# A change to a kernel

A Trainium2 kernel in raw Bass. Each change is traced through the code before it is run; then its result is given, and at the end why.

## The inputs

The reference program's inputs, by name, type and shape:

~~~text
x: float32 [256, 512]
src: int32 [4096]
dst: int32 [4096]
edge_weight: float32 [4096]
L0_gnn_weight: float32 [512, 512]
L0_gnn_bias: float32 [512]
L0_mix_Wq: float32 [512, 512]
L0_mix_bq: float32 [512]
L0_mix_Wk: float32 [512, 512]
L0_mix_bk: float32 [512]
L0_mix_Wv: float32 [512, 512]
L0_mix_bv: float32 [512]
L0_mix_Wp: float32 [512, 512]
L0_mix_bp: float32 [512]
L0_ffn_r_w1: float32 [512, 128]
L0_ffn_r_b1: float32 [128]
L0_ffn_r_w2: float32 [128, 3]
L0_ffn_r_b2: float32 [3]
L0_ffn_wq0: float32 [512, 512]
L0_ffn_wk0: float32 [512, 512]
L0_ffn_wv0: float32 [512, 512]
L0_ffn_wo0: float32 [512, 512]
L0_ffn_wq1: float32 [512, 512]
L0_ffn_wk1: float32 [512, 256]
L0_ffn_wv1: float32 [512, 256]
L0_ffn_wo1: float32 [512, 512]
L0_ffn_wq2: float32 [512, 512]
L0_ffn_wk2: float32 [512, 64]
L0_ffn_wv2: float32 [512, 64]
L0_ffn_wo2: float32 [512, 512]
L1_gnn_Wm: float32 [512, 256]
L1_gnn_bm: float32 [256]
L1_gnn_W1: float32 [512, 128]
L1_gnn_b1: float32 [128]
L1_gnn_gamma: float32 [128]
L1_gnn_beta: float32 [128]
L1_gnn_W2: float32 [128, 512]
L1_gnn_b2: float32 [512]
L1_mix_Wq: float32 [512, 512]
L1_mix_Wk: float32 [512, 512]
L1_mix_Wv: float32 [512, 512]
L1_mix_Wo: float32 [512, 512]
L1_mix_omega_q: float32 [64, 64]
L1_mix_omega_k: float32 [64, 64]
L1_ffn_router_w1: float32 [128, 512]
L1_ffn_router_b1: float32 [128]
L1_ffn_router_w2: float32 [8, 128]
L1_ffn_router_b2: float32 [8]
L1_ffn_norm_s_w: float32 [512]
L1_ffn_norm_s_b: float32 [512]
L1_ffn_norm_t_w: float32 [512]
L1_ffn_norm_t_b: float32 [512]
L1_ffn_sp_in_w: float32 [4, 1536, 512]
L1_ffn_sp_in_b: float32 [4, 1536]
L1_ffn_sp_out_w: float32 [4, 512, 512]
L1_ffn_sp_out_b: float32 [4, 512]
L1_ffn_tq_w: float32 [4, 512, 512]
L1_ffn_tq_b: float32 [4, 512]
L1_ffn_tk_w: float32 [4, 512, 512]
L1_ffn_tk_b: float32 [4, 512]
L1_ffn_tv_w: float32 [4, 512, 512]
L1_ffn_tv_b: float32 [4, 512]
L1_ffn_tp_w: float32 [4, 512, 512]
L1_ffn_tp_b: float32 [4, 512]
L1_ffn_cross_in_w: float32 [1536, 512]
L1_ffn_cross_in_b: float32 [1536]
L1_ffn_cross_out_w: float32 [512, 512]
L1_ffn_cross_out_b: float32 [512]
L1_ffn_norm_mlp_w: float32 [512]
L1_ffn_norm_mlp_b: float32 [512]
L1_ffn_mlp_w1: float32 [2048, 512]
L1_ffn_mlp_b1: float32 [2048]
L1_ffn_mlp_w2: float32 [512, 2048]
L1_ffn_mlp_b2: float32 [512]
~~~

## The kernel

This version passes the check below. Parts that the changes do not touch are left out, as marked.

~~~python
from contextlib import ExitStack
import numpy as np
import concourse.bass as bass
from concourse import mybir
ALU = mybir.AluOpType
ACT = mybir.ActivationFunctionType
AX = mybir.AxisListType
F32 = mybir.dt.float32
BF16 = mybir.dt.bfloat16
I32 = mybir.dt.int32
F32R = mybir.dt.float32r
P = 128
N = 256
D = 512
H = 8
NT = N // P
DC = D // P
HP = H // 2
# ... lines 19 to 29 left out
FC = 4 * D // P
# ... lines 31 to 34 left out
RAW = 12
# ... lines 36 to 55 left out
def pair_of(p):
    return [2 * p, 2 * p + 1] if 0 <= p < HP else []
def meanwhile(a, p):
    jobs = MEANWHILE.get(a, [])
    return jobs[0:2] if p == HP else jobs[2:] if p == HP + 1 else []
def both(*names):
    return [f"{n}.{t}" for n in names for t in range(2)]
# ... lines 63 to 83 stand in the diff
SPLIT_SCORES = ["ffn", "sp", "cr"]
LAST_JOB = {w: f"{w}.1" for w in WEIGHTS} | {"graph": "g.out.1"}
LAST_JOB |= {f"up_{i}": f"up.{2 * i + 1}" for i in range(4)} | {f"down_{i}": "down.1" for i in range(4)}
ROW_DONE = {"mix_k": "mix_k.1", "mix_v": "mix_v.1", "gnn": "mix_p.1", "mix_p": "mix_p.1", "graph_in": "g.hid",
            "graph_out": "g.out.1", "sp_v": "sp_v.1", "tm_v": "tm_v.1", "cr_v": "cr_v.1", "cr_o": "cr_o.1",
# ... lines 89 to 91 left out
def ring():
    first, width, holds, n = [], [], [], 0
# ... lines 94 to 104 left out
RING_AT, RING_WIDTH, RING_HOLDS = ring()
def loads_until(n):
    return sum(RING_HOLDS[m] is not None for m in range(n % RAW, n + 1, RAW))
def held_last(n):
    return next((RING_HOLDS[m] for m in range(n - RAW, -1, -RAW) if RING_HOLDS[m] is not None), None)
LOW_ON_VECTOR = [4 * WEIGHTS.index(w) + c for w, cs in (("mix_v", (1, 3)), ("mix_q", (1, 3)), ("ffn_q", (2, 3)),
# ... lines 111 to 117 stand in the diff
    with ExitStack() as ctx:
        def sb(name, shape, dt=F32):
            return ctx.enter_context(nc.sbuf_tensor(name, shape, dt))
        def sem(name):
            return ctx.enter_context(nc.semaphore(name))
# ... lines 123 to 129 left out
        XT = [sb(f"XT{i}", [P, DC, N], F32R) for i in range(2)]
        with ExitStack() as counting:
            hot_odd = counting.enter_context(nc.sbuf_tensor("hot_odd", [P, EG, 4, N], F32R))
        XT2 = [sb(f"XT2{i}", [P, DC, N], F32R) for i in range(2)]
        OT = [sb(f"OT{i}", [P, DC, N], F32R) for i in range(2)]
        zT = [sb(f"zT{i}", [P, N], F32R) for i in range(2)]
        Q = sb("Q", [P, DC, N])
        K = sb("K", [P, DC, N])
        V = sb("V", [P, NT, HP, P + 1])
        O = sb("O", [P, NT, D])
        with ExitStack() as early:
            PR = early.enter_context(nc.sbuf_tensor("PR", [P, 4, NT * N], F32))
            PT = early.enter_context(nc.sbuf_tensor("PT", [P, 4, NT * N], F32))
# ... lines 143 to 149 left out
        big2 = sb("big2", [P, 1024])
# ... lines 151 to 154 left out
        ident = sb("ident", [P, P])
# ... lines 156 to 161 left out
        scol = sb("scol", [P, 3 * DC])
# ... lines 163 to 184 left out
        psum_ = sb("psum_", [P, H, NT])
        rprob = sb("rprob", [P, NT, H])
# ... lines 187 to 209 left out
        msg = XT2
        SP, TM = XT, XT2
# ... lines 212 to 215 left out
        banks = [ctx.enter_context(nc.psum_tensor(f"bank{i}", [P, 512], F32)) for i in range(8)]
        acc = banks[6:8]
# ... lines 218 to 222 left out
        split_high = sem("split_high")
        split_low = sem("split_low")
        q_high, q_low, k_high = sem("q_high"), sem("q_low"), sem("k_high")
        row_loaded = [sem(f"row_loaded{i}") for i in range(ROWS)]
        full = [sem(f"bank_full{i}") for i in range(ROTATING)]
        read = [sem(f"bank_read{i}") for i in range(ROTATING)]
        acc_full, acc_read = sem("acc_full"), sem("acc_read")
        x_loaded = [sem(f"x_loaded{t}") for t in range(NT)]
        edges_loaded, params_loaded = sem("edges_loaded"), sem("params_loaded")
        scol_loaded, tcol_loaded = sem("scol_loaded"), sem("tcol_loaded")
        consts = sem("consts")
        gate_max, gate_neg, gate_exp = sem("gate_max"), sem("gate_neg"), sem("gate_exp")
        hots_src, hots_squared, hots_weighted = sem("hots_src"), sem("hots_squared"), sem("hots_weighted")
        weight_parts, hots_copied = sem("weight_parts"), sem("hots_copied")
        hots_plain, hots_scaled = sem("hots_plain"), sem("hots_scaled")
        hots_used, counts_full, sums_full = sem("hots_used"), sem("counts_full"), sem("sums_full")
        dst_ready, sq_ready, row_sum, pool_read = sem("dst_ready"), sem("sq_ready"), sem("row_sum"), sem("pool_read")
        ln_var, ln_rstd, ln_out = sem("ln_var"), sem("ln_rstd"), sem("ln_out")
        biases_added, graph_biased = sem("biases_added"), sem("graph_biased")
# ... lines 242 to 248 stand in the diff
        def bank(job):
            return banks[TURN[job][1]]
        def filled(eng, job):
            eng.wait_ge(full[TURN[job][1]], TURN[job][0] + 1)
        def stored(eng, job):
            eng.wait_ge(read[TURN[job][1]], TURN[job][0] + 1)
        def full_of(job):
            return full[TURN[job][1]]
        def read_of(job):
            return read[TURN[job][1]]
        def quarter(w, c):
            return 4 * WEIGHTS.index(w) + c
        def low_ready(eng, k):
            if k in LOW_ON_VECTOR:
                eng.wait_ge(low_done[1], LOW_ON_VECTOR.index(k) + 1)
            else:
                eng.wait_ge(low_done[0], LOW_ON_POOL.index(k) + 1)
        def raw(k, choice=None):
            at = RING_AT[k] % RAW
# ... lines 268 to 270 left out
        def parts(k):
            i, c = divmod(k, 4)
            return wh[:, i % SPLIT, c, :], wl[:, i % SPLIT, c, :]
        def high_out(eng, job):
            eng.wait_ge(high_taken, HIGH.index(job) + 1)
# ... lines 276 to 288 left out
        def row(name):
            return rslot[:, BIAS_ROWS.index(name) % ROWS, :]
        def column(name, i=0):
            return col[:, COLS[name][0] + i:COLS[name][0] + i + 1]
        def by_pair(ap):
            return ap.rearrange("p (h n) -> p h n", h=HP)
        def token(t):
            return slice(t * P, (t + 1) * P)
        block = ctx.enter_context(nc.Block())
        @block.sync
        def _(sp):
            for t in range(NT):
                sp.dma_start(X[:, t, :], x[t * P:(t + 1) * P, :]).then_inc(x_loaded[t], 16)
            index = {}
            def load_row(name):
                i = BIAS_ROWS.index(name)
# ... lines 305 to 314 left out
            def load_quarter(w, c, choice=0):
                family, part = (w.split("_") + [""])[:2]
# ... lines 317 to 372 left out
        def _(pe):
            mm, transpose = nc.tensor.matmul, nc.tensor.transpose
            def take(job):
                turn, b = TURN[job]
                if turn:
                    pe.wait_ge(read[b], turn)
                return banks[b]
            def keep_warm(n, ps=acc[0]):
                for _ in range(n):
                    mm(ps[:, 0:P], ident[:, :], ident[:, :], start=True, stop=True)
# ... lines 383 to 391 left out
            def with_low(ps, w, src, t):
                for c in range(DC):
                    last = mm(ps[:, :], src[1][:, c, token(t)], parts(quarter(w, c))[0], start=False, stop=c == DC - 1)
                last.then_inc(full_of(f"{w}.{t}"), 1)
# ... lines 396 to 420 left out
            def per_token(w, src, t, turned=None):
                if turned:
                    high_out(pe, f"{turned}.{t}")
                ps = take(f"{w}.{t}")
                with_high(ps, w, src, t)
                if turned:
                    stored(pe, f"{turned}.{t}")
                with_low(ps, w, src, t)
            LAG = 2
            def both_tiles(w, src):
                pss = [take(f"{w}.{t}") for t in range(NT)]
                for c in range(DC + LAG):
# ... lines 433 to 442 left out
                    high, low = parts(quarter(w, b))
# ... lines 444 to 448 left out
            def routed_halves(w, src, high, low):
                pss = [take(f"{w}.{j}") for j in range(2)]
                def passes(c, w_part, x_part, begin=False, end=False):
                    for j in range(2):
# ... lines 453 to 456 left out
                        if end:
                            last.then_inc(full_of(f"{w}.{j}"), 1)
                high(0)
                for c in range(FETCHED):
                    pe.wait_ge(high_done, quarter(w, c) + 1)
# ... lines 462 to 468 left out
                high(1)
                low(1)
                for c in range(FETCHED, DC):
                    pe.wait_ge(high_done, quarter(w, c) + 1)
                    passes(c, 0, 0)
# ... lines 474 to 486 stand in the diff
                for i in range(2):
                    high(i)
                    for j in range(2):
                        features_with_high(pss[j], w, src, j, (2 * i, 2 * i + 1), i == 0)
                for i in range(2):
                    low(i)
                    if i == 0:
                        for j in range(2):
                            features_with_low(pss[j], w, src, j, (0, 1))
                for j in range(2):
                    features_with_low(pss[j], w, src, j, (2, 3)).then_inc(full_of(jobs[j]), 1)
            def two_chunks(prefix, src, n):
                pss = [take(f"{prefix}.{j}") for j in range(2)]
                for t in range(NT):
                    pe.wait_ge(ln_out, 2 * n + t + 1)
                    for j in range(2):
                        for f in range(2):
                            at = f * N + t * P
# ... lines 505 to 556 left out
            def linear_products(name, qphi, first):
                if name == "per":
                    keep_warm(5)
                pe.wait_ge(phi_ready, first + 4)
# ... lines 561 to 563 left out
                for t in range(NT):
                    for p in range(HP):
                        at = t * H + 2 * p
                        last = mm(ps[:, at:at + 2], qphi[:, p, token(t)], KS[:, p, :], start=True, stop=True)
                last.then_inc(full_of(f"{name}.den"), 1)
                for t in range(NT):
                    ps = take(f"{name}.num.{t}")
                    for p in range(HP):
                        last = mm(ps[:, token(p)], qphi[:, p, token(t)], KV[:, p, :], start=True, stop=True)
                    last.then_inc(full_of(f"{name}.num.{t}"), 1)
# ... lines 574 to 585 stand in the diff
            def router_hidden(n):
                pe.wait_ge(params_loaded, 16 * 7)
                pe.wait_ge(pool_read, 3 + n)
                ps = take(f"r{n}.hid")
                for c in range(DC):
                    last = mm(ps[:, 0:1], router_w[:, n, token(c)], pool_c[:, c:c + 1], start=c == 0, stop=c == DC - 1)
                last.then_inc(full_of(f"r{n}.hid"), 1)
            def router_logits(n):
# ... lines 594 to 596 left out
                mm(ps[0:1, 0:b - a], hid_c[:, :], col[:, a:b], start=True, stop=True)\
                    .then_inc(full_of(f"r{n}.out"), 1)
            def attention(name, behind_first_scores):
                a, causal = ATTENTIONS.index(name), name == "tm"
                def scores(pair):
# ... lines 602 to 608 left out
                    pss = [take(f"{name}.s{h}") for h in pair]
# ... lines 610 to 612 left out
                    if not causal:
                        for t in range(NT):
                            at, last_tile = slice(t * N, (t + 1) * N), t == NT - 1
                            for q, k in ((0, 0), (0, 1), (1, 0)):
                                for i in range(2):
                                    last = mm(pss[i][:, at], halves_of(QR[q], token(t))[i],
                                              halves_of(KR[k], slice(None))[i], start=t == q == k == 0, stop=q == 1,
                                              skip_group_check=True)
                                    if last_tile and q == 1:
                                        last.then_inc(full_of(f"{name}.s{pair[i]}"), 1)
# ... lines 623 to 627 left out
                    for i in range(2):
                        for t in range(NT):
                            last = mm(pss[i][:, t * N + t * P:t * N + (t + 1) * P], ident16[:, :], mask16[:, :],
                                      start=False, stop=True, skip_group_check=True)
                        last.then_inc(full_of(f"{name}.s{pair[i]}"), 1)
# ... lines 633 to 654 stand in the diff
                    if p == 0:
                        behind_first_scores()
                    for job in meanwhile(name, p):
# ... lines 658 to 676 stand in the diff
            transpose(take("gateT")[:, 0:P], gmax[:, 0:1].broadcast_to([P, P]), ident[:, :])\
                .then_inc(full_of("gateT"), 1)
            keep_warm(24)
            to_features("xT0", XN, LN_IN0)
# ... lines 681 to 717 left out
            for t in range(NT):
# ... lines 719 to 721 left out
                last.then_inc(full_of(f"adj.{t}"), 1)
# ... lines 723 to 729 left out
            def turned_whole(i):
                for t in range(NT):
                    stored(pe, f"xT1.{t}")
            routed_halves("ffn_q", XT, lambda i: None, turned_whole)
            for j in range(2):
                per_feature("ffn_k", XT, j)
            pe.wait_ge(att_ready, 1)
# ... lines 737 to 745 stand in the diff
            ps = take("g.feat")
            for t in range(NT):
                high_out(pe, f"xT2.{t}")
                for c in range(DC):
                    for i, part in enumerate(graph_w(c * N, N)):
                        mm(ps[:, t * N:(t + 1) * N], XT[0][:, c, token(t)], part, start=t == c == i == 0, stop=False,
                           skip_group_check=True)
# ... lines 753 to 759 left out
                    turn_tile("xT2", XN, LN_IN1, 1)
# ... lines 761 to 825 left out
            keep_warm(8)
            routed_halves("sp_q", XT, lambda i: pe.wait_ge(split_high, 1 + i), lambda i: pe.wait_ge(split_low, 2 + i))
            for j in range(2):
                per_feature("sp_k", XT, j)
# ... lines 830 to 852 stand in the diff
            fresh_features("up_0", ["up.0", "up.1"], XT, lambda i: pe.wait_ge(split_high, 9 + i),
                           lambda i: stored(pe, f"xT4.{i}"))
            for j in range(2, FC // 2):
                per_feature(f"up_{j // 2}", XT, j, f"up.{j}")
            for t in range(NT):
# ... lines 858 to 865 left out
                last.then_inc(full_of(f"down.{t}"), 1)
        @block.vector
        def _(dve):
            v = nc.vector
            steps = [0]
            def link(ins):
                steps[0] += 1
                ins.then_inc(dve_step, 1)
                dve.wait_ge(dve_step, steps[0])
# ... lines 875 to 903 left out
            def weight_low(w):
                for c in range(DC):
                    k = quarter(w, c)
                    if k in LOW_ON_VECTOR:
                        dve.wait_ge(high_done, k + 1)
                        hi, lo = parts(k)
                        v.tensor_tensor(lo, raw(k), hi.bitcast(F32), ALU.subtract).then_inc(low_done[1], 1)
            def turned_low(prefix, pair, t):
                job = f"{prefix}.{t}"
                high_out(dve, job)
                v.tensor_tensor(pair[1][:, :, token(t)], bank(job)[:, :].rearrange("p (c n) -> p c n", c=DC),
                                pair[0][:, :, token(t)].bitcast(F32), ALU.subtract).then_inc(read_of(job), 1)
# ... lines 916 to 919 left out
            def value_row(t, name):
                job = f"{name}.{t}"
                filled(dve, job)
                v.tensor_tensor(V[:, t, :, 0:P], by_pair(bank(job)[:, :]), by_pair(row_there(name)), ALU.add)\
                    .then_inc(read_of(job), 1)
# ... lines 925 to 943 left out
            def by_head(ap):
                return ap.rearrange("p (h d) -> p h d", h=H)
# ... lines 946 to 962 left out
            def route(n, k, groups):
                w = k * groups
                a, b = (0, K0) if n == 0 else (K0, K0 + 2 * K1)
                lg, pr, hit, at = r[:, 0:w], r[:, 8:8 + w], r[:, 16:16 + w], r[:, 24:24 + groups]
# ... lines 967 to 983 left out
            def spatial_low():
                for j in range(2):
                    job = f"sp_o.{j}"
                    dve.wait_ge(split_high, 5 + j)
                    for f in range(2):
                        c = 2 * j + f
                        last = v.scalar_tensor_tensor(SP[1][:, c, :], bank(job)[:, f * N:(f + 1) * N],
                                                      scol[:, 2 * DC + c:2 * DC + c + 1], SP[0][:, c, :].bitcast(F32),
                                                      ALU.add, ALU.subtract)
                    last.then_inc(read_of(job), 1)
            def attention(name, behind_first_scores):
                a, causal = ATTENTIONS.index(name), name == "tm"
                for p in range(HP + 1):
                    for h in pair_of(p):
                        filled(dve, f"{name}.s{h}")
                        ps = bank(f"{name}.s{h}")
                        if causal:
                            v.tensor_reduce(nmax[:, h, 0:1], ps[:, 0:P], AX.X, ALU.max, negate=True)
                            v.tensor_reduce(nmax[:, h, 1:2], ps[:, N:2 * N], AX.X, ALU.max, negate=True)\
                                .then_inc(score_max, 1)
                        else:
                            v.tensor_reduce(nmax[:, h, :], ps[:, :].rearrange("p (t n) -> p t n", t=NT), AX.X, ALU.max,
                                            negate=True).then_inc(score_max, 1)
                    if p == 0:
                        behind_first_scores()
                    for h in pair_of(p - 1):
# ... lines 1010 to 1023 stand in the diff
                v.tensor_tensor(X[:, t, :], bank(job)[:, :], X[:, t, :], ALU.add).then_inc(read_of(job), 1)
                stored(dve, job)
            def scaled_query(job, j, bias):
# ... lines 1027 to 1030 left out
                last.then_inc(read_of(job), 1)
            def query_low(name, j):
                dve.wait_ge(q_high, 2 * SPLIT_SCORES.index(name) + j + 1)
                v.tensor_tensor(chunks(QR[1], j), chunks(Q, j), chunks(QR[0], j).bitcast(F32), ALU.subtract)\
                    .then_inc(q_low, 1)
            def key_low(name, j, bias):
                job = f"{name}_k.{j}"
                dve.wait_ge(k_high, 2 * SPLIT_SCORES.index(name) + j + 1)
# ... lines 1039 to 1160 left out
            for j in range(2):
                job = f"ffn_q.{j}"
                dve.wait_ge(q_high, j + 1)
                v.scalar_tensor_tensor(chunks(QR[1], j), by_chunk(job), SCALE, chunks(QR[0], j).bitcast(F32), ALU.mult,
                                       ALU.subtract).then_inc(read_of(job), 1)
            for j in range(2):
                job = f"ffn_k.{j}"
                dve.wait_ge(k_high, j + 1)
                v.tensor_tensor(chunks(KR[1], j), by_chunk(job), chunks(KR[0], j).bitcast(F32), ALU.subtract)\
                    .then_inc(read_of(job), 1)
            def ffn_values():
                filled(dve, "ffn_v.1")
# ... lines 1173 to 1180 stand in the diff
                    turned_low("xT2", XT, 0)
                ln_apply(LN_IN1, t, X, XN)
            turned_low("xT2", XT, 1)
            filled(dve, "g.feat")
            brow = row_there("graph_in")
            v.tensor_tensor(mfeat, bank("g.feat")[:, :].rearrange("p (t n) -> p t n", t=NT),
                            brow[:, 0:N].unsqueeze(1).broadcast_to([P, NT, N]), ALU.add).then_inc(read_of("g.feat"), 1)
            for i in range(2):
                job = f"g.msg.{i}"
                high_out(dve, job)
                v.tensor_tensor(chunks(msg[1], i), by_chunk(job), chunks(msg[0], i).bitcast(F32), ALU.subtract)\
                    .then_inc(read_of(job), 1)
            filled(dve, "per_v.1")
            v.tensor_copy(V[:, 1, :, 0:P], by_pair(bank("per_v.1")[:, :])).then_inc(read_of("per_v.1"), 1)
# ... lines 1195 to 1210 left out
            def exp_in(u, f_job, n_job):
                filled(dve, f_job)
                v.tensor_scalar(PR[:, u, :], bank(f_job)[:, :], 50.0, None, ALU.min).then_inc(read_of(f_job), 1)
                filled(dve, n_job)
                v.tensor_scalar(PT[:, u, :], bank(n_job)[:, :], 1e-16, -0.5, ALU.max, ALU.mult)\
                    .then_inc(read_of(n_job), 1)
            def exp_out(u, dst):
                dve.wait_ge(phi_exp, 4 + u + 1)
                v.scalar_tensor_tensor(dst, PT[:, u, :], 1e-8, PR[:, u, :], ALU.max, ALU.mult).then_inc(phi_ready, 1)
            exp_in(0, "per.kf.0", "per.kn.0")
            exp_in(1, "per.kf.1", "per.kn.1")
            exp_in(2, "per.qf.0", "per.qn.0")
            exp_out(0, kphi_p[:, 0, :])
            exp_out(1, kphi_p[:, 1, :])
            exp_in(3, "per.qf.1", "per.qn.1")
            exp_out(2, qphi_p[:, 0:2, :].rearrange("p c n -> p (c n)"))
# ... lines 1227 to 1232 stand in the diff
                last = v.tensor_scalar(graph_out[:, t, :], graph_out[:, t, :], 0.0, valid[:, t:t + 1], ALU.max, ALU.mult)
            link(last)
            for t in range(NT):
                turned_low("per.oT", OT, t)
# ... lines 1237 to 1244 left out
            for t in range(NT):
                job = f"r1.xT.{t}"
                pool_tile(job).then_inc(read_of(job), 1)
# ... lines 1248 to 1257 left out
            for j in range(2):
                low_of(XT, chunks(xsf, j), j, 1 + j).then_inc(split_low, 1)
                scale_shift(f"xT3.{j}", xtf, j, "nt_w", "nt_b").then_inc(read_of(f"xT3.{j}"), 1)
            for w in ("sp_q", "sp_k"):
                weight_low(w)
            for j in range(2):
                low_of(XT2, chunks(xtf, j), j, 3 + j).then_inc(split_low, 1)
# ... lines 1265 to 1269 left out
            for j in range(2):
                key_low("sp", j, lambda c: scol[:, DC + c:DC + c + 1])
            value_row(0, "sp_v")
            attention("sp", lambda: value_row(1, "sp_v"))
# ... lines 1274 to 1287 stand in the diff
                job = f"tm_o.{j}"
                filled(dve, job)
                for f in range(2):
# ... lines 1291 to 1293 left out
                last.then_inc(read_of(job), 1)
            for j in range(2):
                stored(dve, f"tm_o.{j}")
                low_of(TM, chunks(tmf, j), j, 7 + j).then_inc(split_low, 1)
            for j in range(2):
                query_low("cr", j)
            for j in range(2):
# ... lines 1301 to 1308 stand in the diff
            for t in range(NT):
                job = f"cr_o.{t}"
                filled(dve, job)
                v.tensor_tensor(XN[:, t, :], bank(job)[:, :], XN[:, t, :], ALU.add).then_inc(read_of(job), 1)
# ... lines 1313 to 1316 left out
            scale_shift("xT4.1", xsf, 1, "nm_w", "nm_b").then_inc(full_form, 1)
            dve.wait_ge(split_high, 9)
            scale_shift("xT4.0", xsf, 0, "nm_w", "nm_b").then_inc(full_form, 1)
            dve.wait_ge(full_form, 4)
            for j in range(2):
                low_of(XT, chunks(xsf, j), j, 9 + j).then_inc(read_of(f"xT4.{j}"), 1)
# ... lines 1323 to 1334 left out
        def _(act):
# ... lines 1336 to 1379 left out
            def turned_high(prefix, pair, tiles=range(NT)):
                for t in tiles:
                    job = f"{prefix}.{t}"
                    filled(act, job)
                    if prefix == "xT1":
                        act.wait_ge(pool_read, t + 1)
                    s.copy(pair[0][:, :, token(t)], bank(job)[:, :].rearrange("p (c n) -> p c n", c=DC))\
                        .then_inc(high_taken, 1)
            def elu_exp(u):
                act.wait_ge(phi_in, u + 1)
                s.activation(PT[:, u, :], PT[:, u, :], ACT.Exp).then_inc(phi_exp, 1)
# ... lines 1391 to 1394 left out
            def attention(name, *meanwhile):
                a, causal = ATTENTIONS.index(name), name == "tm"
                quarters = [quarter(w, c) for w in meanwhile for c in range(DC)]
                for h in range(H):
                    act.wait_ge(score_max, H * a + h + 1)
                    if h >= 4:
                        filled(act, f"{name}.t{h - 4}")
                    for t in range(NT):
                        keys = P if causal and t == 0 else N
                        last = s.activation(PR[:, h % 4, t * N:t * N + keys], bank(f"{name}.s{h}")[:, t * N:t * N + keys],
# ... lines 1405 to 1410 stand in the diff
                    last = s.activation(dst[:, c, :], bank(job)[:, f * N:(f + 1) * N], ACT.Identity, bias=bias(c),
                                        scale=scale if isinstance(scale, float) else scale(c))
                return last
            def scaled(job, dst, j, square=None):
                filled(act, job)
                flat = lambda ap: ap[:, 2 * j:2 * j + 2, :].rearrange("p c n -> p (c n)")
                last = s.activation(flat(dst), bank(job)[:, :], ACT.Copy, scale=SCALE)
                if square is not None:
                    last = s.activation(flat(square), bank(job)[:, :], ACT.Square, scale=SCALE)
                last.then_inc(read_of(job), 1)
            def query_high(name):
                for j in range(2):
                    stored(act, f"{name}_q.{j}")
                    s.copy(QR[0][:, 2 * j:2 * j + 2, :], Q[:, 2 * j:2 * j + 2, :]).then_inc(q_high, 1)
            def key_high(name, bias):
                for j in range(2):
                    filled(act, f"{name}_k.{j}")
                    shifted(f"{name}_k.{j}", KR[0], bias, j).then_inc(k_high, 1)
            def take_whole(job, dst, view=lambda ap: ap):
                filled(act, job)
                s.copy(dst, view(bank(job)[:, :])).then_inc(read_of(job), 1)
# ... lines 1432 to 1482 left out
            for j in range(2):
                filled(act, f"ffn_k.{j}")
                s.copy(KR[0][:, 2 * j:2 * j + 2, :].rearrange("p c n -> p (c n)"), bank(f"ffn_k.{j}")[:, :])\
                    .then_inc(k_high, 1)
            take_whole("attT", attT[:, :, :].rearrange("p t n -> p (t n)"))
            weight_high("ffn_o")
# ... lines 1489 to 1495 stand in the diff
            take_whole("per_v.0", V[:, 0, :, 0:P], by_pair)
            for j in range(2):
                scaled(f"per_k.{j}", K, j, ksq)
            for i in range(2):
                job = f"g.msg.{i}"
                filled(act, job)
                s.copy(msg[0][:, 2 * i:2 * i + 2, :].rearrange("p c n -> p (c n)"), bank(job)[:, :]).then_inc(high_taken, 1)
# ... lines 1503 to 1526 left out
            for j in range(2):
                stored(act, f"xT3.{j}")
                s.copy(XT2[0][:, 2 * j:2 * j + 2, :], xtf[:, 2 * j:2 * j + 2, :]).then_inc(split_high, 1)
# ... lines 1530 to 1534 left out
            weight_high("tm_k")
            attention("sp", "tm_v", "sp_o")
            act.wait_ge(tcol_loaded, 16)
            for j in range(2):
# ... lines 1539 to 1550 stand in the diff
                stored(act, f"tm_o.{j}")
                s.copy(TM[0][:, 2 * j:2 * j + 2, :], tmf[:, 2 * j:2 * j + 2, :]).then_inc(split_high, 1)
            weight_high("cr_o")
# ... lines 1554 to 1560 stand in the diff
                if j == 1:
                    act.wait_ge(full_form, 3)
                shifted(f"xT4.{j}", XT[0], lambda c: column("nm_b", c), j, lambda c: column("nm_w", c))\
                    .then_inc(split_high, 1)
            for j in range(FC // 2):
# ... lines 1566 to 1572 left out
                last.then_inc(read_of(job), 1)
# ... lines 1574 to 1576 left out
        def _(pool):
# ... lines 1578 to 1592 left out
            def weight_low(w, choice=None):
                for c in range(DC):
                    k = quarter(w, c)
                    if k in LOW_ON_POOL:
                        pool.wait_ge(high_done, k + 1)
# ... lines 1598 to 1603 stand in the diff
                    e = n * EG + c
                    g.tensor_scalar(hots(n)[0][:, c, 0, :], iota16[:, :], edge_f[:, 0, e:e + 1], None, ALU.is_equal)\
# ... lines 1606 to 1645 left out
            pool.wait_ge(dinv_ready, 1)
            rsqrt(LN_FFN)
            pool.wait_ge(route_ready, 1)
# ... lines 1649 to 1654 stand in the diff
            slot = BIAS_ROWS.index("graph_out")
            pool.wait_ge(row_loaded[slot % ROWS], 16 * (slot // ROWS + 1))
            for t in range(NT):
# ... lines 1658 to 1660 left out
                pool.wait_ge(graph_biased, t + 1)
            weight_low("per_o")
            rsqrt(LN_X3)
# ... lines 1664 to 1672 stand in the diff
def chunked(w):
    k, n = w.shape
    return w.reshape(k // P, P, n).transpose(1, 0, 2).reshape(P, k // P * n)
def by_column(b):
    return b.reshape(-1, P).T
def kernel(**inputs):
# ... lines 1679 to 1682 left out
    def heads(w):
# ... lines 1684 to 1688 left out
    for j, part in enumerate("qkv"):
# ... lines 1690 to 1738 left out
~~~

## The check

Each version is built for the chip and then run in the instruction-level simulator with its race detector on. The run must end, and the outputs must be finite and agree with the reference within bounds. A version can fail by a data race, a semaphore race, a deadlock, NaN or inf, wrong values, a read of memory that it has not written, or a refusal by the build. The simulator fills memory that was never written with NaN and refuses most reads of bytes that still belong to an earlier tile.

## Change 1, to the kernel above

~~~diff
--- before.py
+++ after.py
@@ -63,21 +63,20 @@
 def attention_jobs(a):
     out = []
     for p in range(HP + 2):
-        out += [f"{a}.s{h}" for h in pair_of(p)] + meanwhile(a, p) + [f"{a}.t{h}" for h in pair_of(p - 1)]
-        if p == 0:
-            out += both("sp.oT") if a == "tm" else [f"{a}_v.1"]
+        out += [f"{a}.s{h}" for h in pair_of(p)] + [f"{a}_v.1"][0:p == 0] + meanwhile(a, p)
+        out += [f"{a}.t{h}" for h in pair_of(p - 1)] + [f"{a}.r{p - HP + 1}"][0:HP - 1 <= p <= HP]
     return out
 JOBS = (["gateT"] + both("xT0", "mix_v", "mix_k", "mix_q", "gnn") + both("mix.kv") + ["mix.den"]
         + both("mix.num", "mix.oT") + ["cntT"] + both("mix_p", "adj")
         + both("xT1") + ["r0.hid", "r0.out"] + both("ffn_q", "ffn_k") + ["attT", "ffn_v.0"]
-        + attention_jobs("ffn") + both("ffn.oT", "ffn_o")
+        + attention_jobs("ffn") + both("ffn_o")
         + ["xT2.0", "g.feat", "per_v.0", "xT2.1"] + both("per_k", "g.msg") + ["per_v.1", "g.hid"] + both("per_q")
         + ["g.zT"] + both("per.kf", "per.kn", "per.qf", "per.qn", "g.out")
         + both("per.kv") + ["per.den"] + both("per.num", "per.oT", "per_o")
         + both("r1.xT") + ["r1.hid", "r1.out"] + both("xT3", "sp_q", "sp_k") + ["sp_v.0"]
-        + attention_jobs("sp") + ["tm_k.1"] + both("tm_v") + attention_jobs("tm")
-        + both("cr_q", "tm.oT", "tm_o", "cr_k") + ["cr_v.0"] + attention_jobs("cr")
-        + both("cr.oT", "cr_o", "xT4") + [f"up.{j}" for j in range(FC // 2)] + both("down"))
+        + attention_jobs("sp") + ["tm_k.1"] + ["tm_v.0"] + attention_jobs("tm")
+        + both("cr_q", "tm_o", "cr_k") + ["cr_v.0"] + attention_jobs("cr")
+        + both("cr_o", "xT4") + [f"up.{j}" for j in range(FC // 2)] + both("down"))
 ROTATING = 6
 TURN = {name: divmod(i, ROTATING) for i, name in enumerate(JOBS)}
 ATTENTIONS = ["ffn", "sp", "tm", "cr"]
@@ -111,7 +110,7 @@
                                                         ("ffn_k", (1, 3)), ("per_o", (1,)), ("sp_q", (2, 3)),
                                                         ("sp_k", (1, 3))) for c in cs]
 LOW_ON_POOL = [k for k in range(4 * len(WEIGHTS)) if k not in LOW_ON_VECTOR]
-HIGH = both("xT0", "mix.oT", "xT1", "ffn.oT", "xT2", "g.msg", "per.oT", "sp.oT", "tm.oT", "cr.oT")
+HIGH = both("xT0", "mix.oT", "xT1", "xT2", "g.msg", "per.oT")
 LN_IN0, LN_FFN, LN_IN1, LN_GRAPH, LN_X3, LN_Z, LN_MLP = range(7)
 def build(nc, x, edges, gate, cols, rows, router_rows, routers, omegas, weights, ffn_w, sp_w, tm_w,
           sp_cols, tm_cols, sp_row, tm_row, out):
@@ -242,7 +241,8 @@
         deg_ready, dinv_ready = sem("deg_ready"), sem("dinv_ready")
         adj_ready, att_ready = sem("adj_ready"), sem("att_ready")
         phi_in, phi_exp, phi_ready = sem("phi_in"), sem("phi_exp"), sem("phi_ready")
-        score_max = sem("score_max")
+        score_max, sums_inverted = sem("score_max"), sem("sums_inverted")
+        heads_high, heads_low = sem("heads_high"), sem("heads_low")
         logit_max, logit_exp, route_ready = sem("logit_max"), sem("logit_exp"), sem("route_ready")
         out_ready, out_stored = sem("out_ready"), sem("out_stored")
         dve_step = sem("dve_step")
@@ -474,13 +474,30 @@
                     passes(c, 0, 1)
                     low_ready(pe, quarter(w, c))
                     passes(c, 1, 0, end=c == DC - 1)
-            def per_feature(w, src, j, job=None, turned=None):
+            def heads_there(part, name, j):
+                pe.wait_ge(part, 2 * ATTENTIONS.index(name) + j + 1)
+            def projected(w, name):
+                pss = [take(f"{w}.{t}") for t in range(NT)]
+                def with_heads_high(t, j):
+                    heads_there(heads_high, name, j)
+                    for c in (2 * j, 2 * j + 1):
+                        low_ready(pe, quarter(w, c))
+                        for i, part in enumerate(parts(quarter(w, c))):
+                            mm(pss[t][:, :], OT[0][:, c, token(t)], part, start=c == i == 0, stop=False)
+                for t in range(NT):
+                    with_heads_high(t, 0)
+                for t in range(NT):
+                    with_heads_high(t, 1)
+                    for j in range(2):
+                        heads_there(heads_low, name, j)
+                    with_low(pss[t], w, OT, t)
+            def per_feature(w, src, j, job=None, heads=None):
                 ps = take(job or f"{w}.{j % 2}")
-                if turned:
-                    high_out(pe, f"{turned}.1")
+                if heads:
+                    heads_there(heads_high, heads, 1)
                 features_with_high(ps, w, src, j, range(DC), True)
-                for t in range(NT) if turned else []:
-                    stored(pe, f"{turned}.{t}")
+                if heads:
+                    heads_there(heads_low, heads, 1)
                 features_with_low(ps, w, src, j, range(DC)).then_inc(full_of(job or f"{w}.{j % 2}"), 1)
             def fresh_features(w, jobs, src, high, low):
                 pss = [take(job) for job in jobs]
@@ -574,12 +591,7 @@
             def heads_to_features(name):
                 for t in range(NT):
                     ps = take(f"{name}.oT.{t}")
-                    if t == 0 and name in ("ffn", "cr"):
-                        keep_warm(4, ps)
-                    if name in ATTENTIONS:
-                        pe.wait_ge(acc_read, 1 + 2 * ATTENTIONS.index(name) + t + 1)
-                    else:
-                        stored(pe, f"{name}.num.{t}")
+                    stored(pe, f"{name}.num.{t}")
                     for c in range(DC):
                         last = transpose(ps[:, token(c)], O[:, t, token(c)], ident[:, :])
                     last.then_inc(full_of(f"{name}.oT.{t}"), 1)
@@ -633,22 +645,34 @@
                 def turn_probs(h):
                     stored(pe, f"{name}.s{h}")
                     ps = take(f"{name}.t{h}")
-                    for i, (k, q) in enumerate([(0, 0), (0, 1), (1, 1)] + [(1, 0)] * (not causal)):
+                    for i, (k, q) in enumerate([(0, 0), (0, 1)] + [(1, 0)] * (not causal) + [(1, 1)]):
                         last = transpose(ps[:, token(i)], PR[:, h % 4, q * N + k * P:q * N + (k + 1) * P], ident[:, :])
                     last.then_inc(full_of(f"{name}.t{h}"), 1)
-                def values(h):
-                    stored(pe, f"{name}.t{h}")
-                    if h == 0:
+                def values(p):
+                    for h in pair_of(p):
+                        stored(pe, f"{name}.t{h}")
+                    if p == 0:
                         for t in range(NT):
                             stored(pe, f"{name}_v.{t}")
-                    pt, lo = PT[:, h % 4, :], 64 * (h % 2)
+                    at = p % 2 * N
                     for t in range(NT):
-                        o = acc[t][:, 64 * h:64 * h + 64]
-                        first = pt[:, token(t)]
-                        last = mm(o, first, V[:, 0, h // 2, lo:lo + 64], start=True, stop=causal and t == 0)
-                        if not (causal and t == 0):
-                            last = mm(o, pt[:, token(3 - t)], V[:, 1, h // 2, lo:lo + 64], start=False, stop=True)
-                    return last
+                        skip = P if causal and t == 1 else 0
+                        for i, h in enumerate(pair_of(p)):
+                            s = slice(64 * i, 64 * i + 64)
+                            last = mm(acc[p // 2][s, at + skip:at + N], V[:, t, p, s],
+                                      PT[:, h % 4, t * N:(t + 1) * N - skip], start=at == t == 0,
+                                      stop=at > 0 and t == NT - 1, skip_group_check=True)
+                    if at:
+                        last.then_inc(acc_full, 1)
+                def spread_sums(j):
+                    pe.wait_ge(sums_inverted, 2 * a + j + 1)
+                    ps = take(f"{name}.r{j}")
+                    for p in (2 * j, 2 * j + 1):
+                        for t in range(NT):
+                            at = p % 2 * N + t * P
+                            pair = rprob[:, t, 2 * p:2 * p + 2].unsqueeze(2).broadcast_to([P, 2, 64])
+                            last = transpose(ps[:, at:at + P], pair, ident[:, :])
+                    last.then_inc(full_of(f"{name}.r{j}"), 1)
                 for p in range(HP + 2):
                     if p < HP:
                         scores(pair_of(p))
@@ -658,19 +682,18 @@
                         w, j = job.split(".")
                         if job == "tm_q.0":
                             pe.wait_ge(split_low, 5)
-                        if job == "sp_o.0":
-                            for t in range(NT):
-                                stored(pe, f"sp.oT.{t}")
-                        per_feature(w, XT2 if name == "sp" else OT, int(j))
+                        per_feature(w, XT2 if name == "sp" else OT, int(j), heads="sp" if w == "sp_o" else None)
                     if p == 1:
                         pe.wait_ge(acc_read, 1 + NT * a)
                         pe.wait_ge(row_sum, 1)
-                    for i in range(2):
-                        for h in pair_of(p - 1)[i:i + 1]:
-                            turn_probs(h)
-                        for h in pair_of(p - 2)[i:i + 1]:
-                            last = values(h)
-                last.then_inc(acc_full, 1)
+                    for h in pair_of(p - 1):
+                        turn_probs(h)
+                    if p == HP - 1:
+                        spread_sums(0)
+                    if p >= 2:
+                        values(p - 2)
+                    if p == HP:
+                        spread_sums(1)
             pe.wait_ge(consts, FIRST_CONSTS)
             keep_warm(8)
             pe.wait_ge(gate_max, 1)
@@ -737,9 +760,7 @@
             turn_table("attT", att)
             per_token("ffn_v", XT, 0)
             attention("ffn", lambda: per_token("ffn_v", XT, 1))
-            heads_to_features("ffn")
-            for t in range(NT):
-                per_token("ffn_o", OT, t, "ffn.oT")
+            projected("ffn_o", "ffn")
             for c in range(DC):
                 low_ready(pe, quarter("graph", c))
             turn_tile("xT2", XN, LN_IN1, 0)
@@ -830,23 +851,17 @@
             per_token("sp_v", XT, 0)
             attention("sp", lambda: per_token("sp_v", XT, 1))
             per_feature("tm_k", XT2, 1)
-            for t in range(NT):
-                per_token("tm_v", XT2, t)
-            attention("tm", lambda: heads_to_features("sp"))
-            def spatial_low(i):
-                if i == 0:
-                    heads_to_features("tm")
-                stored(pe, f"sp_o.{i}")
-            fresh_features("cr_q", ["cr_q.0", "cr_q.1"], SP, lambda i: pe.wait_ge(split_high, 5 + i), spatial_low)
-            for j in range(2):
-                per_feature("tm_o", OT, j, turned="tm.oT")
+            per_token("tm_v", XT2, 0)
+            attention("tm", lambda: per_token("tm_v", XT2, 1))
+            fresh_features("cr_q", ["cr_q.0", "cr_q.1"], SP, lambda i: pe.wait_ge(split_high, 5 + i),
+                           lambda i: stored(pe, f"sp_o.{i}"))
+            for j in range(2):
+                per_feature("tm_o", OT, j, heads="tm")
             fresh_features("cr_k", ["cr_k.0", "cr_k.1"], TM, lambda i: pe.wait_ge(split_high, 7 + i),
                            lambda i: pe.wait_ge(split_low, 6 + i))
             per_token("cr_v", TM, 0)
             attention("cr", lambda: per_token("cr_v", TM, 1))
-            heads_to_features("cr")
-            for t in range(NT):
-                per_token("cr_o", OT, t, "cr.oT")
+            projected("cr_o", "cr")
             keep_warm(8)
             two_chunks("xT4", ZN, LN_MLP)
             keep_warm(3)
@@ -1010,14 +1025,17 @@
                         w = 3 * P if causal else 4 * P
                         filled(dve, f"{name}.t{h}")
                         v.tensor_copy(PT[:, h % 4, 0:w], bank(f"{name}.t{h}")[:, 0:w]).then_inc(read_of(f"{name}.t{h}"), 1)
+                        if h in (3, H - 2):
+                            j, hs = h // 4, slice(h // 4 * 4, h // 4 * 4 + 4)
+                            stored(dve, f"{name}.s{4 * j + 3}")
+                            v.reciprocal(rprob[:, :, hs].rearrange("p t h -> p h t"), psum_[:, hs, :])\
+                                .then_inc(sums_inverted, 1)
                 if name == "tm":
                     spatial_low()
-                stored(dve, f"{name}.s{H - 1}")
-                link(v.reciprocal(rprob[:, :, :].rearrange("p t h -> p h t"), psum_[:, :, :]))
-                dve.wait_ge(acc_full, a + 1)
-                for t in range(NT):
-                    v.tensor_tensor(by_head(O[:, t, :]), by_head(acc[t][:, :]),
-                                    rprob[:, t, :].unsqueeze(2).broadcast_to([P, H, 64]), ALU.mult).then_inc(acc_read, 1)
+                for j in range(2):
+                    dve.wait_ge(acc_full, 2 * a + j + 1)
+                    stored(dve, f"{name}.r{j}")
+                    v.tensor_tensor(O[:, j, :], acc[j][:, :], O[:, j, :], ALU.mult).then_inc(acc_read, 1)
             def add_to_x(job):
                 t = int(job[-1])
                 filled(dve, job)
@@ -1173,8 +1191,6 @@
                 v.tensor_copy(V[:, 1, :, 0:P], by_pair(bank("ffn_v.1")[:, :])).then_inc(read_of("ffn_v.1"), 1)
             attention("ffn", ffn_values)
             for t in range(NT):
-                turned_low("ffn.oT", OT, t)
-            for t in range(NT):
                 add_to_x(f"ffn_o.{t}")
                 ln_stats(LN_IN1, t, X)
                 if t:
@@ -1227,6 +1243,7 @@
             diagonals("per")
             exp_out(3, qphi_p[:, 2:4, :].rearrange("p c n -> p (c n)"))
             weight_low("per_o")
+            dve.wait_ge(heads_low, 2)
             linear_out("per")
             for t in range(NT):
                 dve.wait_ge(graph_biased, t + 1)
@@ -1274,14 +1291,8 @@
             dve.wait_ge(tcol_loaded, 16)
             for j in range(2):
                 scaled_query(f"tm_q.{j}", j, lambda c: tcol[:, c:c + 1])
-            for t in range(NT):
-                value_row(t, "tm_v")
-            def spatial_turned():
-                for t in range(NT):
-                    turned_low("sp.oT", OT, t)
-            attention("tm", spatial_turned)
-            for t in range(NT):
-                turned_low("tm.oT", OT, t)
+            value_row(0, "tm_v")
+            attention("tm", lambda: value_row(1, "tm_v"))
             for j in range(2):
                 scaled_query(f"cr_q.{j}", j, lambda c: column("cr_bq", c))
             for j in range(2):
@@ -1301,8 +1312,6 @@
                 key_low("cr", j, lambda c: column("cr_bk", c))
             value_row(0, "cr_v")
             attention("cr", lambda: value_row(1, "cr_v"))
-            for t in range(NT):
-                turned_low("cr.oT", OT, t)
             for t in range(NT):
                 last = v.tensor_tensor(XN[:, t, :], XN[:, t, :], row_there("cr_o"), ALU.add)
             link(last)
@@ -1405,6 +1414,16 @@
                                             ACT.Exp, bias=nmax[:, h, t:t + 1], accum_out=psum_[:, h, t:t + 1])
                     last.then_inc(read_of(f"{name}.s{h}"), 1)
                     round_quarter(quarters[h])
+                act.wait_ge(heads_low, 2 * a)
+                for j in range(2):
+                    job = f"{name}.r{j}"
+                    filled(act, job)
+                    s.copy(O[:, j, :], bank(job)[:, :]).then_inc(read_of(job), 1)
+                if name == "tm":
+                    filled(act, "sp_o.1")
+                for j in range(2):
+                    act.wait_ge(acc_read, 1 + NT * a + j + 1)
+                    s.copy(OT[0][:, 2 * j:2 * j + 2, :].rearrange("p c n -> p (c n)"), O[:, j, :]).then_inc(heads_high, 1)
             def shifted(job, dst, bias, j, scale=1.0):
                 for f in range(2):
                     c = 2 * j + f
@@ -1489,7 +1508,6 @@
             weight_high("graph")
             take_whole("ffn_v.0", V[:, 0, :, 0:P], by_pair)
             attention("ffn", "per_k", "per_v")
-            turned_high("ffn.oT", OT)
             turned_high("xT2", XT, [0])
             weight_high("per_q")
             turned_high("xT2", XT, [1])
@@ -1539,12 +1557,10 @@
                 filled(act, f"tm_k.{j}")
                 shifted(f"tm_k.{j}", K, lambda c: tcol[:, DC + c:DC + c + 1], j).then_inc(read_of(f"tm_k.{j}"), 1)
             weight_high("cr_q")
-            turned_high("sp.oT", OT)
             attention("tm", "tm_o", "cr_k")
             for j in range(2):
                 filled(act, f"sp_o.{j}")
                 shifted(f"sp_o.{j}", SP[0], lambda c: scol[:, 2 * DC + c:2 * DC + c + 1], j).then_inc(split_high, 1)
-            turned_high("tm.oT", OT)
             weight_high("cr_v")
             query_high("cr")
             for j in range(2):
@@ -1554,7 +1570,6 @@
             key_high("cr", lambda c: column("cr_bk", c))
             weight_high("up_0")
             attention("cr", "up_1", "up_2")
-            turned_high("cr.oT", OT)
             weight_high("up_3")
             for j in range(2):
                 filled(act, f"xT4.{j}")
@@ -1598,6 +1613,11 @@
                         hi, lo = parts(k)
                         g.tensor_tensor(lo, raw(k, choice), hi.bitcast(F32), ALU.subtract).then_inc(low_done[0], 1)
                         low_ready(pool, k)
+            def heads_lows(name):
+                for j in range(2):
+                    pool.wait_ge(heads_high, 2 * ATTENTIONS.index(name) + j + 1)
+                    high, low = [part[:, 2 * j:2 * j + 2, :].rearrange("p c n -> p (c n)") for part in OT]
+                    g.tensor_tensor(low, O[:, j, :], high.bitcast(F32), ALU.subtract).then_inc(heads_low, 1)
             def source_hots(n, cs=range(EG)):
                 hots_free(pool, n)
                 for c in cs:
@@ -1649,6 +1669,7 @@
             weight_low("ffn_q", g.value_load(ridx[0:1, 0:1], min_val=0, max_val=K0 - 1))
             for w in ("ffn_k", "ffn_v", "ffn_o", "graph", "per_k", "per_v"):
                 weight_low(w)
+            heads_lows("ffn")
             rsqrt(LN_IN1)
             weight_low("per_q")
             rsqrt(LN_GRAPH)
@@ -1664,9 +1685,15 @@
             rsqrt(LN_Z)
             pool.wait_ge(route_ready, 2)
             weight_low("sp_q", g.value_load(ridx[0:1, 2:3], min_val=0, max_val=K1 - 1))
-            for w in ("sp_k", "sp_v", "tm_q", "tm_k", "tm_v", "sp_o", "cr_q", "tm_o", "cr_k", "cr_v", "cr_o",
-                      "up_0", "up_1", "up_2"):
+            for w in ("sp_k", "sp_v", "tm_q", "tm_k", "tm_v", "sp_o"):
                 weight_low(w)
+            heads_lows("sp")
+            for w in ("cr_q", "tm_o", "cr_k"):
+                weight_low(w)
+            heads_lows("tm")
+            for w in ("cr_v", "cr_o", "up_0", "up_1", "up_2"):
+                weight_low(w)
+            heads_lows("cr")
             rsqrt(LN_MLP)
             for w in ("up_3", "down_0", "down_1", "down_2", "down_3"):
                 weight_low(w)
~~~

### Trace

1. The diff, hunk by hunk.
- JOBS: `.oT` jobs of the four attentions go; `r0`, `r1` come; `tm_v.1` moves inside tm.
- HIGH: four attention entries removed.
- Semaphores: `sums_inverted`, `heads_high`, `heads_low` added.
- PE: `projected`, and `per_feature(heads=)`.
- PE: `heads_to_features` keeps only the linear case.
- PE attention: new order in `turn_probs`; `values(p)` writes acc[p // 2] feature-major; `spread_sums` fills r banks; `acc_full` rises twice.
- PE calls: `projected` for ffn_o and cr_o; tm_v.1 runs behind tm's first scores.
- DVE attention: reciprocals at h = 3 and 6; a product of acc and O.
- DVE callers: `turned_low` of attention heads removed; wait `heads_low` 2 before `linear_out`.
- ACT attention: a tail copying r to O, then O to OT[0]; `turned_high` calls removed.
- Pool: `heads_lows` writes OT[1].

2. Does PE take banks in JOBS order? For p=0 the list gives s0, s1, v.1; PE runs scores, then `behind_first_scores`. p=1: s2 s3 t0 t1. p=3: s6 s7 t4 t5 r0 (p-HP+1 = 0). p=4: the meanwhile jobs, t6 t7 r1. PE runs `scores`, meanwhile, `turn_probs`, `spread_sums(0)` at p=3 and `spread_sums(1)` at p=4. The orders agree.

3. Is the value product laid out correctly? Non-causal PT is now (k0q0, k0q1, k1q0, k1q1), so `PT[:, h % 4, t*N:(t+1)*N]` is key tile t against 256 queries. Causal has three blocks; t=1 uses columns 256:384 and writes at+128:at+256. Head i writes partitions 64i to 64i+63. V's slice is [128, 64] and the moving operand [128, 256] or [128, 128]. Shapes match.

4. Can the two heads clear each other's bits? `start=at == t == 0` is true once per head and bank. The PSUM page of the Trainium skill states that `first_mm` clears the bank only on the quadrants written. Head 0 covers quadrants 0 and 1, head 1 quadrants 2 and 3. At p=1, at=256, start is false and those columns' bits are clear, so the first write overwrites. No accumulation is lost.

5. Do the reciprocals read finished sums? At h=3 DVE waits for s3; ACT runs exps in order, so psum_[:, 0:4, :] is complete. At h=6 it waits for s7. ACT's exp 7 needs `score_max` 8 (given at p=3) and t3. Both shapes are [P, 4, 2]. `rprob` reaches PE through `sums_inverted` 2a+j+1.
The `spread_sums` operand is a [P, 2, 64] broadcast, partitions on dim 0. The passing code transposes a broadcast [P, P] view; whether the builder flattens the extra dimension is not printed, so nothing rests on it.

6. Who owns O? ACT writes r into O[:, j, :], DVE waits `stored(dve, f"{name}.r{j}")` and multiplies in place, ACT waits `acc_read`, and Pool subtracts. The next writer is either ACT behind `act.wait_ge(heads_low, 2 * a)` or per's `linear_out` behind `heads_low` 2. For a=1 the wait is 2, for a=2 it is 4. O's reuse is ordered.

7. Can OT be overwritten while sp_o reads it? Tm's tail has `filled(act, "sp_o.1")` before writing OT[0], and Pool's OT[1] write waits for tm's `heads_high`. That protects the operands. Sp_o itself needs `heads_high` 4 and `heads_low` 4; Pool runs `heads_lows("sp")` right after sp_o's weight lows, whose highs come during sp's exps. Sp_o can therefore fill its banks.

8. `acc_full` and `acc_read` counts. Ffn (a=0): PE adds 1 after p=1 and 1 after p=3; DVE waits 1, 2; `acc_read` goes from 1 to 3. PE's p=1 wait in sp is 1+2=3, and sp ends at 5. In tm, ACT's tail waits 1+4+0+1 = 6, then 7. The values are right; who gives 6, and when?

9. DVE in tm, after the p loop:
`if name == "tm": spatial_low()`, and only then `dve.wait_ge(acc_full, 2 * a + j + 1)` and the product with `.then_inc(acc_read, 1)`.
So `acc_read` 6 is issued behind `spatial_low`. That begins with `dve.wait_ge(split_high, 5 + j)`, i.e. 5 for j=0 and 6 for j=1.

10. Who brings `split_high` to 5? The sequence of waits fixes it: sp_q uses 1 and 2, the XT2 copies from xT3 give 3 and 4, sp_o gives 5 and 6 (cr_q waits `5 + i`), the TM copies give 7 and 8, and xT4 gives 9 and 10. The sp_o increments are in ACT's body:
`attention("tm", "tm_o", "cr_k")`, then `filled(act, f"sp_o.{j}")`, `shifted(f"sp_o.{j}", SP[0], ...).then_inc(split_high, 1)`.
They stand after the whole tm attention call. The copies giving 7 and 8 are further behind.

11. Run ACT through tm. Eight exps, `heads_low` 4 met, r0 and r1 copied to O, sp_o.1 filled. Then `act.wait_ge(acc_read, 1 + NT * a + j + 1)` waits for 6 while the value is 5. DVE has copied t0 to t7, inverted the sums, and sits in `spatial_low` at `split_high` ≥ 5 with the value 4. ACT waits for DVE's product, DVE for ACT's SP[0] write. Each is ahead of the other's needed instruction in its own in-order stream.

12. Could another engine break the cycle? In tm, PE only increments `acc_full` and full banks. `acc_read` 6 could come elsewhere only if another increment existed, but then PE's `1 + NT * a` accounting would not hold. Pool's `heads_lows("tm")` waits for ACT. Before the change ACT's attention held no wait on `acc_read`, so it reached the sp_o shifts while DVE was in `spatial_low`; the new tail removes that progress.

13. Other places, briefly. V[:, 0] for tm is written after DVE's sp waits on `acc_full`, so old V reads are over. `projected` forms high by high, high by low and low by high, with full raised once per tile. In ffn, sp and cr no `spatial_low` stands before the product, so their tails progress. PE would stop at cr_q.1, whose bank was sp_o.0's and awaits the read that `spatial_low` gives.

14. Weighing. The broadcast transpose is an unresolved minor doubt. The tm cycle holds on every schedule: ACT at `acc_read` 6, DVE at `split_high` 5. No earlier race or wrong value was found in ffn or sp. The forecast is a deadlock in the tm attention.

Verdict before the run: it deadlocks (chance of passing: 3 in 100).

### Result

The version was refused by the build.

~~~text
AssertionError: matmul: the stationary operand (lhsT) lowers to [[16, 128], [1, 2], [0, 64]], which must be a [K, M] pattern with exactly one free dimension (got 3 dims including the partition dim); slice or rearrange lhsT so its free dims merge (the compiler back end: "RHS AP can only have one free dimension")
  line 372, in build: @block.tensor
  line 762, in _: attention("ffn", lambda: per_token("ffn_v", XT, 1))
  line 692, in attention: spread_sums(0)
  line 674, in spread_sums: last = transpose(ps[:, at:at + P], pair, ident[:, :])
~~~

## Trying a fix

The stationary operand is refused because it has two free dimensions. In `spread_sums`, `pair` takes two neighbouring heads (step 1, count 2) and repeats each 64 times (step 0, count 64). `[1, 2]` and `[0, 64]` cannot merge into one dimension, and `transpose` passes `pair` as lhsT. Change 1 wrote that line; step 5 of the trace left the point open. A repair must give each head its own one-dimensional broadcast, as `gateT` does, and write it to that head's 64 partitions, as `values` does. The V and OT slices used as stationary operands already have one free dimension. Behind the refusal stands the cycle of steps 9 to 11, so `spatial_low` has to follow the products that raise `acc_read`; moving it keeps ACT's order unchanged.

~~~diff
--- before.py
+++ after.py
@@ -671,6 +671,7 @@
                         for t in range(NT):
                             at = p % 2 * N + t * P
-                            pair = rprob[:, t, 2 * p:2 * p + 2].unsqueeze(2).broadcast_to([P, 2, 64])
-                            last = transpose(ps[:, at:at + P], pair, ident[:, :])
+                            for i, h in enumerate(pair_of(p)):
+                                spread = rprob[:, t, h:h + 1].broadcast_to([P, 64])
+                                last = transpose(ps[64 * i:64 * i + 64, at:at + P], spread, ident[:, :])
                     last.then_inc(full_of(f"{name}.r{j}"), 1)
                 for p in range(HP + 2):
@@ -1031,10 +1032,10 @@
                             v.reciprocal(rprob[:, :, hs].rearrange("p t h -> p h t"), psum_[:, hs, :])\
                                 .then_inc(sums_inverted, 1)
-                if name == "tm":
-                    spatial_low()
                 for j in range(2):
                     dve.wait_ge(acc_full, 2 * a + j + 1)
                     stored(dve, f"{name}.r{j}")
                     v.tensor_tensor(O[:, j, :], acc[j][:, :], O[:, j, :], ALU.mult).then_inc(acc_read, 1)
+                if name == "tm":
+                    spatial_low()
             def add_to_x(job):
                 t = int(job[-1])
~~~

Each stationary operand now has the form [16, 128], [0, 64], and the two transposes fill both halves of the same columns, so counts and banks stay the same. In tm, the products raise `acc_read` to 6 and 7, ACT reaches its sp_o shifts, and `spatial_low` then frees the banks; PE first needs one at `cr_q.1`, after its value products. The remaining risk is the 64-row outputs at partition 64 and left-out weight and row waits. Chance of passing: 71 in 100.

The patched version was refused by the build.

~~~text
DOES NOT COMPILE: (Matmult: I-1522)Source Kernel "kernel:"File "kernel.py",line 675 [INTERNAL_ERROR] [NCC_IBIR151] PSUM partition on transpose matrix multiplication outputs must be 0, got partition 64 instead!
[cut]
~~~

### A second try, on top of the first

The first refusal is gone: the operands now lower. The patch fell short in its output, and this message, cut after its first frames, names that: a transpose must write PSUM from partition 0, but got 64. In the patched loop, i = 1 gives `ps[64 * i:64 * i + 64, at:at + P]`, which starts at partition 64, and `transpose` carries the transpose mode to which the rule applies. One repair is the same product without that mode. An `mm` of `spread` with `ident` sums `spread[k, m] * ident[k, n]` over k, so row m at column n receives that head's reciprocal for token n. `values` also writes its second head from partition 64 with `mm`. Each block is one complete product, so `start=True, stop=True` fits, as for the columns of `den` in `linear_products`. The other printed transposes slice only columns.

~~~diff
--- before.py
+++ after.py
@@ -673,5 +673,5 @@
                             for i, h in enumerate(pair_of(p)):
                                 spread = rprob[:, t, h:h + 1].broadcast_to([P, 64])
-                                last = transpose(ps[64 * i:64 * i + 64, at:at + P], spread, ident[:, :])
+                                last = mm(ps[64 * i:64 * i + 64, at:at + P], spread, ident[:, :], start=True, stop=True)
                     last.then_inc(full_of(f"{name}.r{j}"), 1)
                 for p in range(HP + 2):
~~~

The plain product is not subject to the transpose rule, and with finite reciprocals the identity adds only zeros to each value. A later `start=True` clears written-bits in the bank but no data, and no block is accumulated onto, so the finished columns stay. The full count still rises on the last product. What remains open is whether the build accepts the products at partition 64, and the left-out waits around the moved `tm_v.1`. Chance of passing: 75 in 100.

The patched version passed the check.

The run confirms that the build accepts both the one-dimensional operands and the plain products at partition 64, and that the outputs agree; the patched version was not run on a chip. The patch cures the fault. Moving `spatial_low` was not tested alone. With ACT's order as change 1 wrote it, `spatial_low` cannot pass its first wait before tm's products; ACT's `sp_o` shifts ahead of its wait on `acc_read` would be another repair, so the first try's "has to follow" is too strict. Its "must" is too strict as well: a copy of the broadcast pair into a contiguous tile would also give the stationary operand one free dimension. Its statement that PE first needs a bank at `cr_q.1` rests on the job order in `MEANWHILE`, whose definition is left out.

## Why change 1 failed

The rule comes from the build's message: the stationary operand may have exactly one free dimension. The two of `pair` would merge only if the outer step equalled the inner step times the inner count. Here 64 × 0 = 0, and the outer step is 1. In the lines printed, the kernel before the change broadcasts `rprob` only as an operand of a Vector product, outside this rule.

The second refusal came with the first try: as the message puts it, a transpose must write PSUM from partition 0, while the plain float32 products here may start at 64.

On a chip. The build refuses this version, so no program exists and nothing reaches a chip.

The trace in hindsight. Step 5 had the place in hand and dropped it: "whether the builder flattens the extra dimension is not printed, so nothing rests on it". The shape of `rprob`, the slice and the broadcast were printed, and they fix the steps and counts. The accepted call `gmax[:, 0:1].broadcast_to([P, P])` has one free dimension, so it lent no support to `pair`. Step 14 then called this a "minor doubt" and ranked a run-time fault above one met in the build.

The deadlock of steps 9 to 11 follows from the printed code, but no run reached it. The patched version does not have it: DVE's products now stand ahead of `spatial_low`, so ACT gets `acc_read` 6 and 7 and goes on to raise `split_high`.

Step 5's `score_max` 8 holds for ffn alone; in tm the last wait is for 24.

To carry over. When a change hands a broadcast or multi-dimensional view to a matmul or transpose as its stationary operand, write out its step and count pairs and check that the free ones merge into one. Check the output's start partition too: for a float32 transpose, as here, it must be 0. Do this before ranking any run-time fault, since a build refusal is met first.
